# A change to a kernel

A Trainium2 kernel in raw Bass. Each change is traced through the code before it is run; then its result is given, and at the end why.

## The inputs

From the reference program:

~~~python
kernel_name = 'mk_vit_tower_cls_d1_tok_img768_r4_720362'
~~~

The reference program's inputs, by name, type and shape:

~~~text
x: float32 [16, 3, 96, 96]
cls_tok: float32 [1, 1, 192]
L0_tok_W_emb: float32 [768, 192]
L0_tok_b_emb: float32 [192]
L0_tok_pos_embedding: float32 [1, 37, 192]
L0_tok_cls_token: float32 [1, 1, 192]
L0_attn_qkv_w: float32 [576, 192]
L0_attn_out_w: float32 [192, 192]
L0_attn_anchor_q: float32 [1, 12, 192]
L0_attn_w_local: float32 []
L0_attn_w_stride: float32 []
L0_attn_w_global: float32 []
L0_ffn_Wg: float32 [192, 8]
L0_ffn_W1: float32 [8, 192, 768]
L0_ffn_b1: float32 [8, 768]
L0_ffn_W2: float32 [8, 768, 192]
L0_ffn_b2: float32 [8, 192]
~~~

## The kernel

This version passes the check below. Parts that the changes do not touch are left out, as marked.

~~~python
from contextlib import ExitStack
import numpy as np
import concourse.bass as bass
from concourse import mybir
F32 = mybir.dt.float32
F32R = mybir.dt.float32r
I32 = mybir.dt.int32
U32 = mybir.dt.uint32
ALU = mybir.AluOpType
ACT = mybir.ActivationFunctionType
AX = mybir.AxisListType
IMAGES = 16
CH, SIDE, PATCH = 3, 96, 16
GRID = SIDE // PATCH
D = 192
SEQ = GRID * GRID + 2
TOK = IMAGES * SEQ
PER = 3
GTOK = PER * SEQ
GROUPS = -(-IMAGES // PER)
HALF = D // 2
HEADS, HD = 12, 16
# ... lines 23 to 29 left out
KCH = CH * PATCH * PATCH // 128
E, DF = 8, 768
FCH = DF // 128
TOP = 2
SLOTS = 128
REGION = -(-TOK // SLOTS)
# ... lines 36 to 42 stand in the diff
HEAD = 128
TAIL = D - HEAD
DIRECT = GROUPS - 3
REPEATS = ((0, 1, 2), (3, 4, 5), (6, 7))
# ... lines 47 to 52 stand in the diff
def group(g):
    n = min(PER, IMAGES - PER * g)
    return g * GTOK, n * SEQ, n
CONSTS = {
    "ident": (128, 128),
    "band": (GTOK + 1, GTOK),
    "blk": (HALF, HALF),
    "ablk": (HA, HALF),
    "vmask": (GTOK, 2 * PER),
    "strided": (GTOK, GTOK),
    "tri": (GTOK, E * E),
# ... lines 64 to 70 stand in the diff
    "tile": (1, EXTRA * E),
}
OFF = {}
_at = 0
for _n, (_p, _c) in CONSTS.items():
    OFF[_n] = _at
    _at += _c
CONST_COLS = _at
def constants():
    c = np.zeros((128, CONST_COLS), np.float32)
    def put(name, a):
        p, n = CONSTS[name]
        c[:p, OFF[name]:OFF[name] + n] = a.reshape(p, n)
    put("ident", np.eye(128))
    j, s = np.arange(GTOK)[:, None], np.arange(GTOK)[None, :]
    same = j // SEQ == s // SEQ
    band = same & (j >= s - WIN // 2) & (j < s + WIN - WIN // 2)
    pos = np.arange(GTOK) % SEQ
    padded = np.maximum(0, WIN // 2 - pos) + np.maximum(0, pos + (WIN - WIN // 2) - SEQ)
    put("band", np.concatenate([band, padded[None]], 0))
    h = np.arange(HALF) // HD
    put("blk", h[:, None] == h[None, :])
    put("ablk", (np.arange(HA) // ANCH)[:, None] == h[None, :])
    img = (np.arange(GTOK) // SEQ)[:, None] == np.arange(PER)[None, :]
    strided = img & ((np.arange(GTOK) % SEQ % STRIDE) == 0)[:, None]
    put("vmask", np.stack([strided, img], 1))
    put("strided", same & ((np.arange(GTOK) % SEQ % STRIDE) == 0)[:, None])
    e = np.arange(E)
    put("tri", np.broadcast_to((e[:, None] > e[None, :])[None], (GTOK, E, E)))
# ... lines 100 to 107 stand in the diff
    put("tile", np.broadcast_to(np.arange(EXTRA)[:, None], (EXTRA, E)))
    return c
# ... lines 110 to 116 stand in the diff
            def sb(name, shape, dt=F32):
                return stack.enter_context(nc.sbuf_tensor(name, shape, dt))
            return sb
        def sem(name):
            return ctx.enter_context(nc.semaphore(name))
        ps = [ctx.enter_context(nc.psum_tensor(f"ps{i}", [128, 512], F32)) for i in range(8)]
        sb = pool(ctx)
# ... lines 124 to 131 left out
        row = sb("row", [GTOK, GROUPS, TOP, ROW])
        blank = sb("blank", [SLOTS, ROW])
# ... lines 134 to 143 left out
        topi = sb("topi", [GTOK, GROUPS, E], U32)
        sel = sb("sel", [GTOK, GROUPS, TOP, E])
        both = sb("both", [GTOK, GROUPS, E])
        run = sb("run", [GTOK, GROUPS + 1, E])
        pick = sb("pick", [GTOK, TOP, E])
        index = sb("index", [GTOK, GROUPS, TOP], U32)
# ... lines 150 to 158 left out
        sb = pool(attn)
# ... lines 160 to 170 left out
        xhT = sb("xhT", [HALF, 2, TOK])
        xn = sb("xn", [GTOK, GROUPS, D])
        emb = ExitStack()
        sb = pool(emb)
# ... lines 175 to 180 left out
        xT = sb("xT", [128, KCH, TOK])
        wemb = sb("wemb", [128, KCH, D])
        emb.close()
        sb = pool(attn)
# ... lines 185 to 199 left out
        qas = sb("qas", [HA, 2, 2, GTOK])
        reca = sb("reca", [HA, 2, 2, PER])
        attn.close()
        w2_ahead.close()
        moe = ctx.enter_context(ExitStack())
        sb = pool(moe)
# ... lines 206 to 212 stand in the diff
        ge = sb("ge", [1, 2, EXTRA, E])
        tabf = sb("tabf", [1, 2, EXTRA])
        tab = sb("tab", [1, 2, EXTRA], I32)
        xs = sb("xs", [SLOTS, NS, ROW + TAIL])
        xhi = sb("xhi", [128, 2, 2, SLOTS], F32R)
        xlo = sb("xlo", [128, 2, SLOTS], F32R)
# ... lines 219 to 225 stand in the diff
        ident = const("ident")
        blk = const("blk")
        ablk = const("ablk")
        band = const("band")
        vmask = const("vmask")
        tri = const("tri")
        strided = const("strided")
        before = const("before")
# ... lines 234 to 242 left out
        wg_in = sem("wg_in")
        w1_in = sem("w1_in")
        b1_in = sem("b1_in")
        bias_out = sem("bias_out")
        bias_in = sem("bias_in")
        dup_in = [sem(f"dup_in{i}") for i in range(len(REPEATS))]
# ... lines 249 to 256 stand in the diff
        pe_base = sem("pe_base")
        pe_weights_turned = sem("pe_weights_turned")
        pe_embedded = sem("pe_embedded")
        pe_xhat_turned = sem("pe_xhat_turned")
        pe_qk = sem("pe_qk")
        pe_v = sem("pe_v")
# ... lines 263 to 272 left out
        pe_logits = sem("pe_logits")
        pe_places = sem("pe_places")
        pe_counts = sem("pe_counts")
        pe_combine_turned = sem("pe_combine_turned")
        pe_out_bias = sem("pe_out_bias")
        pe_tile_turned = sem("pe_tile_turned")
# ... lines 279 to 284 stand in the diff
        dv_posb_zero = sem("dv_posb_zero")
        dv_class_zero = sem("dv_class_zero")
        dv_one = sem("dv_one")
        dv_patch_rows = sem("dv_patch_rows")
        dv_patches = sem("dv_patches")
        dv_band_diff = sem("dv_band_diff")
# ... lines 291 to 308 left out
        dv_row = sem("dv_row")
        dv_combine = sem("dv_combine")
        dv_count = sem("dv_count")
        dv_tab = sem("dv_tab")
        dv_first = sem("dv_first")
        dv_w1_low = sem("dv_w1_low")
# ... lines 315 to 320 stand in the diff
        ac_anchor_exp = sem("ac_anchor_exp")
        ac_base = sem("ac_base")
        ac_root = sem("ac_root")
        ac_weights = sem("ac_weights")
        ac_anchor_sum = sem("ac_anchor_sum")
        ac_xhat_turned = sem("ac_xhat_turned")
# ... lines 327 to 339 left out
        ac_hidden = sem("ac_hidden")
        ac_hidden_turned = sem("ac_hidden_turned")
        ac_answers = sem("ac_answers")
# ... lines 343 to 345 left out
        gp_blank = sem("gp_blank")
        gp_own = sem("gp_own")
        gp_route_zero = sem("gp_route_zero")
        gp_bias_split = sem("gp_bias_split")
        gp_vexp_zero = sem("gp_vexp_zero")
        gp_blocks_zero = sem("gp_blocks_zero")
# ... lines 352 to 357 stand in the diff
                "p b (i w) -> p w i b", w=GRID)[:, 3 * wh:3 * wh + 3]
        def patch_rows(c, wh):
            return xr[:, 3 * wh:3 * wh + 3, c * PATCH:(c + 1) * PATCH, :]
        def image_rows(c, wh):
            return ximg[:, c, :, 3 * PATCH * wh:3 * PATCH * (wh + 1)].rearrange("p y (w x) -> p w y x", x=PATCH)
        def load_rows(engine, c, i):
            engine.dma_start(ximg[i * IMAGES:(i + 1) * IMAGES, c].rearrange("p y w -> p (y w)"),
                             x.rearrange("b c (i y) w -> c i b (y w)", y=PATCH)[c, i]).then_inc(x_in[c], 16)
        def turned(u):
            return ps[u % 4][:, 0:3 * ROWS].rearrange("p (w i b) -> p w i b", w=3, b=IMAGES)
        def own_columns(g, kind, imgs):
            return qx[:, g % 2, kind].rearrange("p i (b x) -> p i b x", x=GTOK + SEQ)[:, :, 0:imgs, 0:SEQ]
        def xhat_bank(g):
            return ps[7] if g >= 4 else ps[g % 2]
# ... lines 372 to 377 stand in the diff
            engine.wait_ge(pe_weights_turned, 6)
            engine.wait_ge(pe_base, 1)
        def embedding_over(engine):
            engine.wait_ge(pe_embedded, GROUPS)
        def attention_over(engine):
            engine.wait_ge(pe_heads, GROUPS)
        @block.sync
        def _(sp):
# ... lines 386 to 403 left out
            sp.dma_start(b1s[:], b1).then_inc(b1_in, 16)
            sp.dma_start(w1s[TAIL:END, :, 1, :], b1.partition_broadcast(END - TAIL)).then_inc(b1_in, 16)
            for e in range(0, E, 2):
                sp.dma_start(w1s[:, e:e + 2, 0], w1[e:e + 2, 0:HEAD].rearrange("e p f -> p e f")).then_inc(w1_in, 16)
                sp.dma_start(w1s[0:TAIL, e:e + 2, 1], w1[e:e + 2, HEAD:D].rearrange("e p f -> p e f")).then_inc(w1_in, 16)
# ... lines 409 to 415 stand in the diff
                load_w2(e)
            sp.wait_ge(gp_bias_split, 2)
            sp.wait_ge(b1_in, 32)
            sp.dma_start(halves[0], b1hi[:].bitcast(F32)).then_inc(bias_out, 16)
            sp.dma_start(halves[1], b1lo[:].bitcast(F32)).then_inc(bias_out, 16)
            sp.wait_ge(bias_out, 32)
            sp.dma_start(w1s[TAIL:TAIL + 1, :, 1, :], halves[0:1]).then_inc(bias_in, 16)
            sp.dma_start(w1s[BIAS_LO:END, :, 1, :], halves[1:2]).then_inc(bias_in, 16)
            attention_over(sp)
            for e in range(AHEAD, E):
                load_w2(e)
            def repeat_high(e):
                sp.wait_ge(ac_w1_high, e + 1)
                batch = [e in b for b in REPEATS].index(True)
                sp.dma_start(w1hi[TAIL:128, e, 1, :].bitcast(F32), w1hi[0:TAIL, e, 1, :].bitcast(F32)).then_inc(dup_in[batch], 16)
            for e in REPEATS[0]:
                repeat_high(e)
            sp.wait_ge(sent_in, 16 * TOP * GROUPS)
            def load_tile(j):
                if j < E:
                    source = sent[j * REGION]
                else:
                    place_of = sp.value_load(tab[0:1, 1, j - E:j - E + 1], min_val=0, max_val=EMPTY)
                    source = sent[bass.ds(place_of, 1)].rearrange("r p c -> (r p) c")
                sp.dma_start(xs[:, j % NS, 0:D], source[:, 0:D]).then_inc(xs_in[j % NS], 16)
                sp.dma_start(xs[:, j % NS, D:], source[:, HEAD:]).then_inc(xs_in[j % NS], 16)
            for j in range(NS):
# ... lines 443 to 464 stand in the diff
                for _ in range(count):
                    pe.matmul(bank[:, 0:128], ones[:], ones[:], start=True, stop=True)
            def hold_clock_aside(bank, count):
                for _ in range(count):
                    pe.matmul(bank[96:128, 0:128], ones[:, 0:32], ones[:], start=True, stop=True)
# ... lines 470 to 486 left out
            def embed_part(g, k):
                t0, n, _ = group(g)
                ins = pe.matmul(ps[6 + g % 2][0:n, 0:D], xT[:, k, t0:t0 + n], wemb[:, k, :],
                                start=(k == 0), stop=(k == KCH - 1))
                if k == KCH - 1:
                    ins.then_inc(pe_embedded, 1)
# ... lines 493 to 511 left out
            for k, part in enumerate((posa, posb)):
                last = pe.matmul(ps[5][0:GTOK, 0:D], const("repeat"), part[:], start=(k == 0), stop=(k == 1))
# ... lines 514 to 545 left out
            def xhat_turn(g):
                t0, n, _ = group(g)
# ... lines 548 to 561 left out
            def project_qkv(g):
                t0, n, _ = group(g)
# ... lines 564 to 572 left out
                for i in range(2):
                    last = pe.matmul(ps[2][0:n, 0:2 * D], xhT[:, i, t0:t0 + n], wT[:, i, 0:2 * D],
                                     start=(i == 0), stop=(i == 1))
                last.then_inc(pe_qk, 1)
                for i in range(2):
                    last = pe.matmul(ps[3][0:n, 0:D], xhT[:, i, t0:t0 + n], wT[:, i, 2 * D:3 * D],
                                     start=(i == 0), stop=(i == 1))
                last.then_inc(pe_v, 1)
            def project_out(g):
                t0, n, _ = group(g)
# ... lines 583 to 587 left out
            def outputs(g, i):
                t0, n, imgs = group(g)
# ... lines 590 to 599 left out
                for a in range(2):
                    for r in range(PAIRS):
                        hh = i * HH + 2 * r + a
                        pe.matmul(ps[7][TW * r:TW * (r + 1), i * GTOK:i * GTOK + w], vexp[0:n, g % 2, hh, :],
                                  at[0:n, g % 2, hh, 0:w], start=(a == 0), stop=False, skip_group_check=True)
                for kind in range(2):
                    for b in range(imgs):
                        last = pe.matmul(o, kvb[:, g % 2, i, kind * PER + b, :],
                                         qx[:, g % 2, kind, i, b * GTOK:b * GTOK + w],
                                         start=False, stop=(kind == 1 and b == imgs - 1), skip_group_check=True)
                if i == 1:
                    last.then_inc(pe_heads, 1)
            def key_sums(g):
                t0, n, _ = group(g)
# ... lines 614 to 620 left out
            def turn_keys(g):
                t0, n, _ = group(g)
# ... lines 623 to 627 left out
            def turn_queries(g):
                t0, n, imgs = group(g)
# ... lines 630 to 645 left out
            def through_anchors(g):
                t0, n, imgs = group(g)
# ... lines 648 to 672 left out
            def scores(g, m):
                t0, n, _ = group(g)
# ... lines 675 to 684 left out
            def from_anchors(g):
                t0, n, _ = group(g)
# ... lines 687 to 691 left out
            def x2_turn(g):
                t0, n, _ = group(g)
# ... lines 694 to 697 left out
                for i in range(2):
                    last = pe.transpose(ps[1][0:HALF, i * GTOK:i * GTOK + n],
                                        row[0:n, g, 0, i * HALF:(i + 1) * HALF], ident[0:n, 0:n])
                last.then_inc(pe_x2_turned, 1)
            def logits(g):
                t0, n, _ = group(g)
# ... lines 704 to 708 left out
            def places(g):
                t0, n, _ = group(g)
# ... lines 711 to 716 left out
            def turn_combine(gs):
                pe.wait_ge(dv_combine, gs[-1] + 1)
                if gs[0] == 0:
# ... lines 720 to 722 left out
                for g in gs:
                    n = group(g)[1]
                    last = pe.transpose(ps[5][0:E, (g - gs[0]) * GTOK:(g - gs[0]) * GTOK + n], comb[0:n, g, :], ident[0:n, 0:n])
                last.then_inc(pe_combine_turned, 1)
            def output_biases(gs):
                pe.wait_ge(ac_combine_turned, 1 if gs[0] == 0 else 2)
                if gs[0] == 0:
# ... lines 730 to 733 left out
                for g in gs:
                    t0, n, _ = group(g)
                    pe.matmul(ps[(6, 7, 4)[g // 2]][0:n, (g % 2) * 256:(g % 2) * 256 + D], cT[:, t0:t0 + n], b2s[:],
# ... lines 737 to 814 left out
            def turn_tokens(j):
                pe.wait_ge(xs_in[j % NS], 32 * (j // NS + 1))
                if j >= 2:
                    pe.wait_ge(dv_x_low, j - 1)
                pe.transpose(ps[j % 2][:, 0:SLOTS], xs[:, j % NS, 0:HEAD], ident)
                pe.transpose(ps[j % 2][:, SLOTS:2 * SLOTS],
                             xs[:, j % NS, HEAD:D + TAIL],
                             ident).then_inc(pe_tile_turned, 1)
            def of_expert(weights, expert):
                return weights[:, bass.ds(expert, 1)].rearrange("p e f -> p (e f)")
            def hidden(j, expert):
                pe.wait_ge(ac_x_high, j + 1)
                pe.wait_ge(dv_x_low, j + 1)
                for c in range(2):
                    if j >= 1:
                        pe.wait_ge(dv_hidden if c else ac_hidden, j)
                    cols = slice(c * PASS, (c + 1) * PASS)
# ... lines 832 to 840 left out
            def turn_hidden(j):
# ... lines 842 to 844 left out
                for c in range(2):
                    pe.wait_ge(dv_hidden if c else ac_hidden, j + 1)
# ... lines 847 to 850 left out
            def answers(j, expert):
                if j >= 2:
                    pe.wait_ge(ac_answers, j - 1)
                pe.wait_ge(ac_hidden_turned, j + 1)
                pe.wait_ge(dv_hidden_turned, j + 1)
                for k in range(FCH):
                    last = pe.matmul(ps[6 + j % 2][:, 0:D], hidT[:, k, :],
# ... lines 858 to 863 stand in the diff
            pe.wait_ge(gp_own, 1)
            pe.wait_ge(bias_in, 32)
            experts = {}
            for j in range(TILES + 1):
                if j < E:
                    pe.wait_ge(ac_w1_high, j + 1)
# ... lines 870 to 874 left out
                elif j < TILES:
# ... lines 876 to 878 left out
                if j < TILES:
                    hidden(j, experts[j])
                if j == 1:
                    pe.wait_ge(w2_in, 16 * E)
                if j >= 1:
                    answers(j - 1, experts[j - 1])
                if j + 2 < TILES:
                    turn_tokens(j + 2)
                if j == 0:
# ... lines 888 to 893 stand in the diff
            def link(ins):
                links[0] += 1
                ins.then_inc(dv, 1)
                ve.wait_ge(dv, links[0])
            ve.memset(ones[:], 1.0).then_inc(dv_one, 1)
            ve.memset(posb[0:1, :], 0.0).then_inc(dv_posb_zero, 1)
# ... lines 900 to 903 left out
            def anchor_features():
# ... lines 905 to 907 left out
                ve.scalar_tensor_tensor(anc[3][:], anc[0][:], 0.0, anc[2][:], ALU.max, ALU.add).then_inc(dv_anchors, 1)
# ... lines 909 to 920 left out
            def blend():
                ve.wait_ge(ac_band_exp, 1)
                link(ve.tensor_reduce(wv[:, 3:4], wv[:, 0:3], AX.X, ALU.add))
# ... lines 924 to 934 left out
            def embedded(g):
                n = group(g)[1]
                ve.wait_ge(pe_embedded, g + 1)
                ve.tensor_tensor(h[0:n, g, :], ps[6 + g % 2][0:n, 0:D], hbase[0:n, :], ALU.add).then_inc(dv_embedded, 1)
# ... lines 939 to 948 left out
            def features(g):
                t0, n, _ = group(g)
# ... lines 951 to 960 left out
                link(ve.scalar_tensor_tensor(qtok[0:n, g % 2, :], src[:, 0:D], 0.0, qkexp[0:n, 0:D], ALU.max, ALU.add))
                ve.scalar_tensor_tensor(ktok[0:n, g % KS, :], src[:, D:2 * D], 0.0, qkexp[0:n, D:2 * D],
                                        ALU.max, ALU.add).then_inc(dv_features, 1)
            def scaled_queries(g):
                t0, n, _ = group(g)
# ... lines 966 to 968 left out
                ve.tensor_tensor(prod[0:n, 0:2, :], ps[4][0:n, 0:2 * D].rearrange("p (a c) -> p a c", a=2),
                                 qtok[0:n, g % 2, :].unsqueeze(1).broadcast_to([n, 2, D]), ALU.mult).then_inc(dv_key_sums, 1)
                ve.wait_ge(dv, links[0])
                ve.wait_ge(dv_key_sums, g + 1)
                link(ve.tensor_reduce(den[0:n], prod[0:n].rearrange("p a (h d) -> p a h d", d=HD), AX.X, ALU.add))
                link(ve.tensor_scalar(den[0:n], den[0:n], EPS_DEN, None, ALU.max))
                link(ve.reciprocal(den[0:n], den[0:n]))
                link(ve.tensor_tensor(den[0:n], den[0:n], wvn[0:n, 0:3].unsqueeze(2).broadcast_to([n, 3, HEADS]), ALU.mult))
                if g >= 2:
                    ve.wait_ge(pe_queries_turned, 2 * (g - 1))
                ve.tensor_tensor(qsc[0:n, g % 2].rearrange("p a (h d) -> p a h d", d=HD),
                                 qtok[0:n, g % 2, :].rearrange("p (h d) -> p h d", d=HD).unsqueeze(1).broadcast_to([n, 3, HEADS, HD]),
                                 den[0:n].unsqueeze(3).broadcast_to([n, 3, HEADS, HD]), ALU.mult).then_inc(dv_queries, 1)
            def image_key_sums(g):
                t0, n, imgs = group(g)
                ve.wait_ge(ac_keys_turned, g + 1)
                ve.tensor_reduce(ksum[:, g, :, 0:imgs], kT[:, g % 3, :, 0:n].rearrange("p i (b s) -> p i b s", s=SEQ),
                                 AX.X, ALU.add).then_inc(dv_image_sums, 1)
            def over_anchors(g):
                t0, n, imgs = group(g)
# ... lines 989 to 995 left out
                for i in range(2):
                    ve.tensor_tensor(qas[:, g % 2, i, 0:n].rearrange("p (b s) -> p b s", s=SEQ),
                                     ps[0][0:HA, i * GTOK:i * GTOK + n].rearrange("p (b s) -> p b s", s=SEQ),
                                     r[:, i, :].unsqueeze(2).broadcast_to([HA, imgs, SEQ]), ALU.mult).then_inc(dv_anchored, 1)
            def own_blocks(g, i):
# ... lines 1001 to 1006 left out
                for r in range(PAIRS):
                    c = slice(TW * r, TW * (r + 1))
                    last = ve.tensor_tensor(
                        kvb[c, g % 2, i, :, c].rearrange("p (k b) c -> p k b c", b=PER)[:, :, 0:imgs],
                        ps[5][c, 0:2 * PER * TW].rearrange("p (k b c) -> p k b c", b=PER, c=TW)[:, :, 0:imgs],
                        blk[c, c].unsqueeze(1).unsqueeze(1).broadcast_to([TW, 2, imgs, TW]), ALU.mult)
                last.then_inc(dv_keys_values, 1)
            def windows(g, m):
                t0, n, _ = group(g)
                ve.wait_ge(pe_scores, 4 * g + m + 1)
                ve.tensor_tensor(at[0:n, g % 2, 3 * m:3 * m + 3, 0:n],
                                 ps[6][0:n, 0:3 * n].rearrange("p (a s) -> p a s", a=3),
                                 band[0:n, 0:n].unsqueeze(1).broadcast_to([n, 3, n]), ALU.mult).then_inc(dv_windows, 1)
            def residual(g):
                t0, n, _ = group(g)
                ve.wait_ge(pe_projected, g + 1)
                ve.tensor_tensor(h[0:n, g, :], ps[0][0:n, 0:D], h[0:n, g, :], ALU.add).then_inc(dv_h2, 1)
                ve.wait_ge(dv_h2, g + 1)
                moments(g, n, h[0:n, g, :])
            def tokens_out(g):
                n = group(g)[1]
                normalise(g, n, h[0:n, g, :], row[0:n, g, 0, 0:D], 1).then_inc(dv_x2, 1)
# ... lines 1029 to 1038 left out
            def route(g, found):
# ... lines 1040 to 1048 left out
                link(ve.tensor_tensor(sel[0:n, g], topi[0:n, g, 0:TOP].unsqueeze(2).broadcast_to([n, TOP, E]),
                                      const("order")[0:n, :].unsqueeze(1).broadcast_to([n, TOP, E]), ALU.is_equal))
                ve.tensor_tensor(both[0:n, g, :], sel[0:n, g, 0, :], sel[0:n, g, 1, :], ALU.add).then_inc(dv_both, 1)
                ve.wait_ge(dv_both, 2 * g + 1)
                ve.tensor_tensor(run[:, g + 1, :], run[:, g, :], both[:, g, :], ALU.add).then_inc(dv_both, 1)
# ... lines 1054 to 1059 left out
            def shares(g):
                n = group(g)[1]
                ve.wait_ge(ac_weight_exp, g + 1)
                link(ve.tensor_scalar(share[0:n, g, 1:2], share[0:n, g, 0:1], 1.0, None, ALU.add))
                link(ve.reciprocal(row[0:n, g, 0, D:D + 1], share[0:n, g, 1:2]))
                ve.wait_ge(gp_row, g + 1)
                link(ve.tensor_tensor(row[0:n, g, 1, D:D + 1], row[0:n, g, 0, D:D + 1], share[0:n, g, 0:1], ALU.mult))
            def send(g, placed):
                n = group(g)[1]
                choose = ve.tensor_tensor(pick[0:n], sel[0:n, g], placed.unsqueeze(1).broadcast_to([n, TOP, E]), ALU.mult)
# ... lines 1070 to 1074 left out
                with nc.allow_low_precision(reason="row numbers: whole, one term of each sum is not zero"):
                    ve.tensor_reduce(index[0:n, g, :], pick[0:n], AX.X, ALU.add).then_inc(dv_row, 1)
# ... lines 1077 to 1081 left out
            def combine(g):
                n = group(g)[1]
                link(ve.tensor_scalar(part[0:n], sel[0:n, g, 0, :], row[0:n, g, 0, D:D + 1], None, ALU.mult))
                ve.scalar_tensor_tensor(comb[0:n, g, :], sel[0:n, g, 1, :], row[0:n, g, 1, D:D + 1], part[0:n],
                                        ALU.mult, ALU.add).then_inc(dv_combine, 1)
                ve.wait_ge(dv_combine, g + 1)
# ... lines 1088 to 1156 left out
            attention_over(ve)
            link(ve.tensor_scalar(xend[TAIL:BIAS_LO], ones[TAIL:BIAS_LO, 0:2].unsqueeze(2).broadcast_to([BIAS_LO - TAIL, 2, SLOTS]),
                                  0.0, None, ALU.mult))
            for r in (TAIL, BIAS_LO):
                link(ve.tensor_copy(xend[r:r + 1], ones[r:r + 1, 0:2].unsqueeze(2).broadcast_to([1, 2, SLOTS])))
            def weights_low(e):
                ve.wait_ge(ac_w1_high, e + 1)
                ve.tensor_tensor(w1lo[:, e, 0], w1s[:, e, 0], w1hi[:, e, 0].bitcast(F32), ALU.subtract)
                ve.tensor_tensor(w1lo[0:TAIL, e, 1], w1s[0:TAIL, e, 1], w1hi[0:TAIL, e, 1].bitcast(F32),
# ... lines 1166 to 1172 left out
            link(ve.tensor_tensor(full[:], counts[:].unsqueeze(2).broadcast_to([1, E, REGION - 1]),
                                  const("full").rearrange("p (e r) -> p e r", e=E), ALU.is_gt))
            link(ve.tensor_reduce(count, full[:], AX.X, ALU.add))
            link(ve.tensor_tensor(ge[:, 0, 0:E, :], count.unsqueeze(1).broadcast_to([1, E, E]),
                                  tri[0:1].rearrange("p (a b) -> p a b", a=E), ALU.mult))
            link(ve.tensor_reduce(start, ge[:, 0, 0:E, :], AX.X, ALU.add))
            link(ve.tensor_tensor(end, start, count, ALU.add))
            link(ve.tensor_scalar(rest, count, -1.0, float(REGION), ALU.mult, ALU.add))
            number = const("tile").rearrange("p (j e) -> p j e", e=E)
            link(ve.tensor_tensor(ge[:, 0], number, end.unsqueeze(1).broadcast_to([1, EXTRA, E]), ALU.is_ge))
            link(ve.tensor_tensor(ge[:, 1], ge[:, 0], rest.unsqueeze(1).broadcast_to([1, EXTRA, E]), ALU.mult))
            link(ve.tensor_reduce(tabf[:], ge[:], AX.X, ALU.add))
            link(ve.tensor_tensor(tabf[:, 1, :], tabf[:, 1, :], number[:, :, 0], ALU.add))
            link(ve.tensor_scalar(tabf[:, 0, :], tabf[:, 0, :], float(E - 1), None, ALU.min))
            link(ve.tensor_scalar(tabf[:, 1, :], tabf[:, 1, :], 1.0, float(EMPTY), ALU.add, ALU.min))
            ve.tensor_copy(tab[:], tabf[:]).then_inc(dv_tab, 1)
            def tokens_low(j):
                ve.wait_ge(ac_x_high, j + 1)
                if j >= 2:
                    ve.wait_ge(pe_hidden, 2 * (j - 1))
# ... lines 1193 to 1204 stand in the diff
                if j >= 1:
                    ve.wait_ge(pe_hidden_turned, 2 * j)
                ve.tensor_scalar(hid[:, PASS:DF], ps[3][:, 0:PASS], 0.0, None, ALU.max).then_inc(dv_hidden, 1)
                if j + 2 < TILES:
                    tokens_low(j + 2)
                ve.wait_ge(pe_hidden_turned, 2 * j + 2)
                if j >= 1:
                    ve.wait_ge(pe_answers, j)
# ... lines 1213 to 1218 stand in the diff
            for c in range(CH):
                for i in range(GRID):
                    if i % 3 == 2:
                        load_rows(ac, c, i)
            ac.wait_ge(dv_one, 1)
            ac.activation(lead[:], ones[0:1, 0:1], ACT.Exp)
            ac.wait_ge(dv_class_zero, 1)
            for c in range(CH):
                ac.wait_ge(x_in[c], 16 * GRID)
                ac.activation(patch_rows(c, 1), image_rows(c, 1), ACT.Copy).then_inc(ac_patch_rows, 1)
                for k in (2 * c, 2 * c + 1):
                    ac.wait_ge(pe_patch_turned, 2 * k + 2)
                    ac.activation(patches_of(1, k), turned(2 * k + 1), ACT.Copy).then_inc(ac_patches, 1)
# ... lines 1232 to 1236 left out
            ac.activation(hbase[:], ps[5][0:GTOK, 0:D], ACT.Copy).then_inc(ac_base, 1)
            ac.wait_ge(dv_eps, 1)
            def root(g, layer):
                t0, n, _ = group(g)
                ac.wait_ge(dv_moments, GROUPS * layer + g + 1)
                ac.activation(rstd[0:n, g:g + 1], mv[0:n, g, 1:2], ACT.Sqrt, bias=epsv[0:n, :]).then_inc(ac_root, 1)
            def xhat_out(g):
                t0, n, _ = group(g)
                ac.wait_ge(pe_xhat_turned, g + 1)
                ac.activation(xhT[:, :, t0:t0 + n],
                              xhat_bank(g)[0:HALF, 0:2 * GTOK].rearrange("p (i t) -> p i t", i=2)[:, :, 0:n],
                              ACT.Copy).then_inc(ac_xhat_turned, 1)
            def weights_out(m):
                i, r3 = m // 2, m % 2
                ac.wait_ge(pe_weights_turned, m + 1)
                ac.activation(wT[:, i, 288 * r3:288 * (r3 + 1)], ps[2 + m][0:HALF, 0:288], ACT.Copy).then_inc(ac_weights, 1)
# ... lines 1253 to 1261 left out
            def anchors_out():
                ac.wait_ge(pe_weights_turned, 5)
                ac.activation(woT[:].rearrange("p i c -> p (i c)"), ps[4][0:HALF, 0:2 * D], ACT.Copy).then_inc(ac_weights, 1)
                ac.wait_ge(pe_weights_turned, 6)
                ac.activation(aqs[:], ps[5][0:GTOK, 160:160 + D], ACT.Copy).then_inc(ac_anchor_sum, 1)
                ac.activation(aq[:].rearrange("p i c -> p (i c)"), ps[5][0:HALF, 0:2 * HA], ACT.Copy).then_inc(ac_weights, 1)
            def heads_out(g):
                t0, n, _ = group(g)
# ... lines 1270 to 1272 left out
                ac.activation(oT[:, g % 2, :, 0:n],
                              ps[7][0:HALF, 0:2 * GTOK].rearrange("p (i t) -> p i t", i=2)[:, :, 0:n], ACT.Copy).then_inc(ac_heads, 1)
            def spread(g):
                t0, n, imgs = group(g)
# ... lines 1277 to 1280 left out
                for hh in range(HH):
                    ins = ac.activation(qlb[:, g % 2, :, hh, 0:n], turned_q, ACT.Copy, scale=blk[:, hh * HD:hh * HD + 1])
                ins.then_inc(ac_local_queries, 1)
                if g >= 2:
                    ac.wait_ge(pe_heads, g - 1)
                ac.activation(own_columns(g, 0, imgs), by_image(ps[2][0:HALF, 2 * GTOK:4 * GTOK], n, imgs), ACT.Copy).then_inc(ac_strided_queries, 1)
# ... lines 1287 to 1289 left out
                ac.activation(qgT[:, g % 2, :, 0:n],
                              ps[1][0:HALF, 0:2 * GTOK].rearrange("p (i t) -> p i t", i=2)[:, :, 0:n], ACT.Copy).then_inc(ac_global_queries, 1)
            def weight(g):
                t0, n, _ = group(g)
# ... lines 1294 to 1296 left out
            def x2_out(g):
                t0, n, _ = group(g)
# ... lines 1299 to 1301 left out
                ac.activation(x2T[:, g % 2, :, 0:n],
                              ps[1][0:HALF, 0:2 * GTOK].rearrange("p (i t) -> p i t", i=2)[:, :, 0:n],
                              ACT.Copy).then_inc(ac_x2_turned, 1)
            ac.wait_ge(dv_qx_zero, 1)
            patches_over(ac)
            def combine_out(c):
                lo, hi = 4 * c * GTOK, (4 * GTOK, TOK)[c]
                ac.wait_ge(pe_combine_turned, c + 1)
                ac.activation(cT[:, lo:hi], ps[5][0:E, 0:hi - lo], ACT.Copy).then_inc(ac_combine_turned, 1)
            def weights_high(e):
                ac.activation(w1hi[:, e, 0], w1s[:, e, 0], ACT.Copy)
                ac.activation(w1hi[0:TAIL, e, 1], w1s[0:TAIL, e, 1], ACT.Copy).then_inc(ac_w1_high, 1)
            for t in range(GROUPS + 5):
                if 0 <= t - 1 < GROUPS:
                    t0, n, _ = group(t - 1)
# ... lines 1317 to 1319 left out
                    ac.activation(kT[:, (t - 1) % 3, :, 0:n],
                                  ps[3][0:HALF, 0:2 * GTOK].rearrange("p (i t) -> p i t", i=2)[:, :, 0:n], ACT.Copy).then_inc(ac_keys_turned, 1)
# ... lines 1322 to 1332 left out
                if t == GROUPS + 3:
                    attention_over(ac)
# ... lines 1335 to 1343 left out
                if 0 <= t - 3 < GROUPS:
                    g = t - 3
                    t0, n, imgs = group(g)
# ... lines 1347 to 1349 left out
                    ac.activation(own_columns(g, 1, imgs), by_image(ps[0][0:HALF, 0:2 * GTOK], n, imgs), ACT.Copy).then_inc(ac_from_anchors, 1)
                if 0 <= t - 6 < GROUPS - 3:
                    weight(t - 6)
                if t < GROUPS:
                    t0, n, _ = group(t)
# ... lines 1355 to 1361 left out
                    ac.activation(vtok[0:n, t % 3, :], ps[3][0:n, 0:D], ACT.Copy).then_inc(ac_v, 1)
# ... lines 1363 to 1374 left out
            weights_high(4)
            def tokens_high(j):
                ac.wait_ge(pe_tile_turned, j + 1)
                if j >= 2:
                    ac.wait_ge(pe_hidden, 2 * (j - 1))
                ac.activation(xhi[:, j % 2], ps[j % 2][:, 0:2 * SLOTS].rearrange("p (i t) -> p i t", i=2), ACT.Copy)
# ... lines 1381 to 1389 stand in the diff
            tokens_high(0)
            tokens_high(1)
            for j in range(TILES):
                ac.wait_ge(pe_hidden, 2 * j + 1)
                if j >= 1:
                    ac.wait_ge(pe_hidden_turned, 2 * j - 1)
                ac.activation(hid[:, 0:PASS], ps[2][:, 0:PASS], ACT.Relu).then_inc(ac_hidden, 1)
                if j >= 1:
                    weigh(j - 1)
                if j + 2 < TILES:
# ... lines 1400 to 1405 left out
                ac.activation(hidT[:, 0:3, :].rearrange("p k t -> p (k t)"), ps[4][:, 0:PASS], ACT.Copy).then_inc(ac_hidden_turned, 1)
            weigh(TILES - 1)
        @block.gpsimd
        def _(po):
            linked = {}
            for k, w in enumerate((w_loc, w_str, w_glo)):
                po.dma_start(wv[:, k:k + 1], w.partition_broadcast(GTOK)).then_inc(wv_in, 16)
            for i in range(2):
                po.dma_start(anc[0][:, i, :], anchor_q.rearrange("o a (b d) -> (o a b) d", d=HD)[i * HA:(i + 1) * HA, :]).then_inc(anc_in, 16)
            def link(ins, signal=gp):
                linked[id(signal)] = linked.get(id(signal), 0) + 1
                ins.then_inc(signal, 1)
                po.wait_ge(signal, linked[id(signal)])
            po.wait_ge(dv_anchors, 2)
            po.wait_ge(consts_in, 16)
            for i in range(2):
                link(po.tensor_tensor(aqT[:, i], anc[3][:, i, :].unsqueeze(1).broadcast_to([HA, HH, HD]),
# ... lines 1423 to 1433 stand in the diff
            po.wait_ge(b1_in, 32)
            link(po.tensor_copy(b1hi[:], b1s[:]), gp_bias_split)
            link(po.tensor_tensor(b1lo[:], b1s[:], b1hi[:].bitcast(F32), ALU.subtract), gp_bias_split)
            def copy_row(g):
                n = group(g)[1]
                po.wait_ge(dv_x2, g + 1)
                link(po.tensor_copy(row[0:n, g, 1, 0:D], row[0:n, g, 0, 0:D]), gp_row)
            def scatter(g):
                n = group(g)[1]
                po.wait_ge(dv_row, g + 1)
                for k in range(TOP):
                    po.indirect_dma_start(sent.rearrange("r p c -> (r p) c"),
                                          bass.IndirectOffsetOnAxis(ap=index[0:n, g, k:k + 1], axis=0),
                                          row[0:n, g, k, :], None).then_inc(sent_in, 16)
            patches_over(po)
            for g in range(GROUPS):
                t0, n, imgs = group(g)
                if g >= 4:
                    copy_row(g - 4)
                po.wait_ge(ac_v, g + 1)
                if g >= 2:
                    po.wait_ge(pe_keys_values, 2 * (g - 1))
                for i in range(2):
                    v = vtok[0:n, g % 3, i * HALF:(i + 1) * HALF].rearrange("p (r c) -> p r c", c=TW)
                    link(po.tensor_tensor(vm[0:n, g % 2, i], v.unsqueeze(2).broadcast_to([n, PAIRS, 2 * PER, TW]),
                                          vmask[0:n, :].unsqueeze(1).unsqueeze(3).broadcast_to([n, PAIRS, 2 * PER, TW]),
                                          ALU.mult), gp_masked_values)
                if g == 0:
                    turning_over(po)
                    embedding_over(po)
                    link(po.memset(kvb[:], 0.0), gp_blocks_zero)
                    link(po.memset(vexp[:], 0.0), gp_vexp_zero)
                if g >= 2:
                    po.wait_ge(pe_heads, g - 1)
                for a in range(2):
                    link(po.tensor_copy(
                        vexp[0:n, g % 2].rearrange("p (r a) c -> p r a c", a=2)[:, :, a, a * HD:(a + 1) * HD],
                        vtok[0:n, g % 3].rearrange("p (r c) -> p r c", c=TW)[:, :, a * HD:(a + 1) * HD]), gp_head_values)
            po.wait_ge(sent_blank, 16)
            copy_row(2)
            scatter(0)
            copy_row(3)
            scatter(1)
            copy_row(4)
            scatter(2)
            scatter(3)
# ... lines 1480 to 1493 stand in the diff
def kernel(**inputs):
    import concourse.bacc as bacc
    from concourse.bass_utils import run_bass_kernel_spmd
    nc = bacc.Bacc("TRN2", target_bir_lowering=False, num_devices=1)
    arrays, args = {}, []
    for name in _INS:
        a = np.ascontiguousarray(inputs[name])
        arrays[f"in_{name}"] = a
        args.append(nc.dram_tensor(f"in_{name}", a.shape, mybir.dt.from_np(a.dtype), kind="ExternalInput").ap())
    arrays["in_constants"] = constants()
    args.append(nc.dram_tensor("in_constants", (128, CONST_COLS), F32, kind="ExternalInput").ap())
    args.append(nc.dram_tensor("out", (IMAGES, SEQ, D), F32, kind="ExternalOutput").ap())
# ... lines 1506 to 1508 left out
~~~

## The check

Each version is built for the chip and then run in the instruction-level simulator with its race detector on. The run must end, and the outputs must be finite and agree with the reference within bounds. A version can fail by a data race, a semaphore race, a deadlock, NaN or inf, wrong values, a read of memory that it has not written, or a refusal by the build. The simulator fills memory that was never written with NaN and refuses most reads of bytes that still belong to an earlier tile. The race detector takes semaphore waits and drains, with what follows from them, as order. Queue order serves between TensorE's matmuls and transposes, except in the row-tile case below; on another engine it does not order a compute instruction's write after an earlier compute instruction's read, whatever the distance. It also counts as data races, when nothing orders them, two engines on one PSUM bank and 32-partition quadrant, reads included; two matmuls from different row tiles of one tiling mode into one bank and quadrant; and two Pool instructions in which different Q7 cores both read or both write the same 16 partitions, the cores being counted from each operand's start partition. A wait on an engine's compute instruction covers its earlier compute instructions. Most reads of SBUF or PSUM bytes last written under another tensor's name are refused, padding included.

## Change 1, to the kernel above

~~~diff
--- before.py
+++ after.py
@@ -36,7 +36,7 @@
 EXTRA = (TOP * TOK - 1) // SLOTS
 TILES = E + EXTRA
 EMPTY = E * REGION
-ROW = D + 2
+ROW = D + 3
 PASS = DF // 2
 AHEAD = 4
 WARM = 30
@@ -47,6 +47,9 @@
 BIAS_LO = 96
 END = BIAS_LO + 1
 NS = 6
+NY = 4
+LAST = 2
+OPEN = TILES - LAST
 EPS_LN = 1e-5
 EPS_DEN = 1e-6
 ROWS = IMAGES * GRID
@@ -64,7 +67,7 @@
     "order": (GTOK, E),
     "before": (GTOK, GTOK),
     "region": (1, E),
-    "number": (128, GROUPS + 1),
+    "number": (128, GROUPS * TOP + 1),
     "repeat": (SEQ, GTOK),
     "expert": (1, E),
     "full": (1, E * (REGION - 1)),
@@ -100,8 +103,9 @@
     put("order", np.broadcast_to(e, (GTOK, E)))
     put("before", j < s)
     put("region", e * REGION * SLOTS)
-    put("number", np.concatenate([np.arange(128)[:, None] + np.arange(GROUPS) * GTOK,
-                                  np.arange(128)[:, None] + TOK], 1))
+    put("number", np.concatenate([(np.arange(128)[:, None, None] + np.arange(GROUPS)[:, None] * GTOK
+                                   + np.arange(TOP) * TOK).reshape(128, GROUPS * TOP),
+                                  np.arange(128)[:, None] + TOP * TOK], 1))
     put("repeat", np.arange(SEQ)[:, None] == (np.arange(GTOK) % SEQ)[None, :])
     put("expert", e)
     put("full", e[:, None] * REGION * SLOTS + np.arange(1, REGION)[None, :] * SLOTS)
@@ -110,7 +114,7 @@
 def build(nc, x, cls_tok, w_emb, b_emb, pos_emb, cls0, qkv_w, out_w, anchor_q, w_loc, w_str, w_glo,
           wg, w1, b1, w2, b2, consts, out):
     sent = nc.dram_tensor("sent", (EMPTY + 1, SLOTS, ROW), F32).ap()
-    sums = nc.dram_tensor("sums", (TOK + SLOTS, D), F32).ap()
+    given = nc.dram_tensor("given", (TOP * TOK + SLOTS, D), F32).ap()
     halves = nc.dram_tensor("halves", (2, E, DF), F32).ap()
     with ExitStack() as ctx:
         def pool(stack):
@@ -206,7 +210,7 @@
         w2s = sb("w2s", [128, E, FCH, D])
         w1hi = sb("w1hi", [128, E, 2, DF], F32R)
         cT = sb("cT", [E, TOK])
-        first = sb("first", [GTOK, GROUPS, D])
+        final = sb("final", [GTOK, GROUPS, D])
         counts = sb("counts", [1, E])
         full = sb("full", [1, E, REGION - 1])
         tiles = sb("tiles", [1, 4, E])
@@ -219,7 +223,9 @@
         xend = sb("xend", [END, 2, SLOTS], F32R)
         hid = sb("hid", [SLOTS, DF])
         hidT = sb("hidT", [128, FCH, SLOTS])
-        ys = sb("ys", [SLOTS, 2, D])
+        ys = sb("ys", [SLOTS, NY, D])
+        tokens = sb("tokens", [SLOTS, TOK])
+        place = sb("place", [SLOTS, LAST, TOK])
         def const(name):
             p, n = CONSTS[name]
             return cst[:p, OFF[name]:OFF[name] + n]
@@ -249,8 +255,9 @@
         w2_in = sem("w2_in")
         sent_blank = sem("sent_blank")
         sent_in = sem("sent_in")
-        sums_in = sem("sums_in")
-        added = sem("added")
+        given_blank = sem("given_blank")
+        given_in = [sem(f"given_in{i}") for i in range(NY)]
+        taken_in = sem("taken_in")
         xs_in = [sem(f"xs_in{i}") for i in range(NS)]
         out_done = sem("out_done")
         pe_patch_turned = sem("pe_patch_turned")
@@ -279,6 +286,7 @@
         pe_hidden = sem("pe_hidden")
         pe_hidden_turned = sem("pe_hidden_turned")
         pe_answers = sem("pe_answers")
+        pe_last_sums = sem("pe_last_sums")
         dv = sem("dv")
         dv_qx_zero = sem("dv_qx_zero")
         dv_eps = sem("dv_eps")
@@ -315,6 +323,8 @@
         dv_x_low = sem("dv_x_low")
         dv_hidden = sem("dv_hidden")
         dv_hidden_turned = sem("dv_hidden_turned")
+        dv_placed = sem("dv_placed")
+        dv_final = sem("dv_final")
         ac_patch_rows = sem("ac_patch_rows")
         ac_patches = sem("ac_patches")
         ac_band_exp = sem("ac_band_exp")
@@ -352,6 +362,7 @@
         gp_masked_values = sem("gp_masked_values")
         gp_head_values = sem("gp_head_values")
         gp_row = sem("gp_row")
+        gp_tokens = sem("gp_tokens")
         block = ctx.enter_context(nc.Block())
         def patches_of(wh, k):
             return xT[:, k, :].rearrange("p (b s) -> p b s", s=SEQ)[:, :, 2:SEQ].rearrange(
@@ -372,6 +383,11 @@
         def by_image(bank, n, imgs):
             return bank.rearrange("p (i t) -> p i t", i=2)[:, :, 0:n].rearrange("p i (b s) -> p i b s", s=SEQ)
         w1lo = w1s[:].bitcast(F32R)
+        def given_landed(engine, j):
+            engine.wait_ge(given_in[j % NY], 16 * (j // NY + 1))
+        def last_bank(g):
+            bank, c = ((0, 0), (1, 0), (2, 0), (3, 0), (7, 0), (7, 256))[g]
+            return ps[bank][0:group(g)[1], c:c + D]
         def patches_over(engine):
             engine.wait_ge(pe_patch_turned, 2 * KCH)
         def turning_over(engine):
@@ -409,7 +425,8 @@
             sp.wait_ge(gp_blank, 1)
             sp.dma_start(sent.rearrange("r p c -> p r c"),
                          blank[:].unsqueeze(1).broadcast_to([SLOTS, EMPTY + 1, ROW])).then_inc(sent_blank, 16)
-            sp.dma_start(sums[TOK:], blank[:, 0:D]).then_inc(sums_in, 16)
+            sp.dma_start(given[0:TOP * TOK].rearrange("(p r) c -> p r c", p=64),
+                         blank[0:64, 0:D].unsqueeze(1).broadcast_to([64, TOP * TOK // 64, D])).then_inc(given_blank, 16)
             def load_w2(e):
                 sp.dma_start(w2s[:, e], w2[e].rearrange("(k p) c -> p k c", p=128)).then_inc(w2_in, 16)
             for e in range(AHEAD):
@@ -443,22 +460,30 @@
                 load_tile(j)
             for e in REPEATS[1]:
                 repeat_high(e)
-            for g in range(GROUPS):
-                t0, n, _ = group(g)
-                sp.wait_ge(dv_first, g + 1)
-                sp.dma_start(sums[t0:t0 + n, :], first[0:n, g, :]).then_inc(sums_in, 16)
             for e in REPEATS[2]:
                 repeat_high(e)
             sp.wait_ge(dv_tab, 1)
             for j in range(NS, TILES):
                 sp.wait_ge(pe_tile_turned, j - NS + 1)
-                sp.wait_ge(added, 16 * (j - NS + 1))
+                given_landed(sp, j - NS)
                 load_tile(j)
-            sp.wait_ge(added, 16 * TILES)
+            for j in range(OPEN - NY, OPEN):
+                given_landed(sp, j)
+            sp.wait_ge(dv_combine, GROUPS)
+            sp.wait_ge(sent_in, 16 * TOP * GROUPS)
+            full_groups = (GROUPS - 1) * GTOK
+            for k in range(TOP):
+                of = given[k * TOK:(k + 1) * TOK]
+                for lo, hi in ((0, 96), (96, GTOK)):
+                    sp.dma_start(row[lo:hi, 0:GROUPS - 1, k, 0:D],
+                                 of[0:full_groups].rearrange("(g p) c -> p g c", p=GTOK)[lo:hi]).then_inc(taken_in, 16)
+                sp.dma_start(row[0:TOK - full_groups, GROUPS - 1, k, 0:D], of[full_groups:]).then_inc(taken_in, 16)
             flat = out.rearrange("b s d -> (b s) d")
-            sp.dma_start(flat.rearrange("(q r) c -> q (r c)", q=IMAGES),
-                         sums[0:TOK].rearrange("(q r) c -> q (r c)", q=IMAGES)).then_inc(out_done, 16)
-            sp.wait_ge(out_done, 16)
+            for g in range(GROUPS):
+                t0, n, _ = group(g)
+                sp.wait_ge(dv_final, g + 1)
+                sp.dma_start(flat[t0:t0 + n], final[0:n, g, :]).then_inc(out_done, 16)
+            sp.wait_ge(out_done, 16 * GROUPS)
         @block.tensor
         def _(pe):
             def hold_clock(bank, count):
@@ -858,6 +883,18 @@
                                      of_expert(w2s[:, :, k, :], expert),
                                      start=(k == 0), stop=(k == FCH - 1))
                 last.then_inc(pe_answers, 1)
+            def last_sums(m):
+                pe.wait_ge(ac_answers, OPEN + m + 1)
+                if m == 0:
+                    pe.wait_ge(dv_placed, LAST)
+                    pe.wait_ge(ac_hidden, TILES)
+                    pe.wait_ge(dv_hidden, TILES)
+                for g in range(GROUPS):
+                    t0, n, _ = group(g)
+                    ins = pe.matmul(last_bank(g), place[:, m, t0:t0 + n], ys[:, (OPEN + m) % NY, :],
+                                    start=(m == 0 and g < GROUPS - 1), stop=(m == LAST - 1), skip_group_check=True)
+                    if m == LAST - 1:
+                        ins.then_inc(pe_last_sums, 1)
             pe.wait_ge(dv_count, 1)
             turn_tokens(0)
             turn_tokens(1)
@@ -888,6 +925,9 @@
                     pe.wait_ge(dv_first, GROUPS)
                 if j < TILES:
                     turn_hidden(j)
+                if j == TILES - 1:
+                    last_sums(0)
+            last_sums(1)
         @block.vector
         def _(ve):
             links = [0]
@@ -1193,12 +1233,16 @@
                 ve.tensor_tensor(xlo[:, j % 2, :], ps[j % 2][:, 0:SLOTS], xhi[:, j % 2, 0].bitcast(F32), ALU.subtract)
                 ve.tensor_tensor(xhi[TAIL:128, j % 2, 1, :], ps[j % 2][TAIL:128, SLOTS:2 * SLOTS],
                                  xhi[TAIL:128, j % 2, 1].bitcast(F32), ALU.subtract).then_inc(dv_x_low, 1)
+            def placed(j):
+                ve.wait_ge(xs_in[j % NS], 32 * (j // NS + 1))
+                ve.tensor_scalar(place[:, j - OPEN, :], tokens[:], xs[:, j % NS, D + TAIL + 2:D + TAIL + 3], None,
+                                 ALU.is_equal).then_inc(dv_placed, 1)
             tokens_low(0)
             tokens_low(1)
             for g in range(GROUPS):
                 t0, n, _ = group(g)
                 ve.wait_ge(pe_out_bias, 2 * (g // 2) + 2)
-                ve.tensor_tensor(first[0:n, g, :], ps[(6, 7, 4)[g // 2]][0:n, (g % 2) * 256:(g % 2) * 256 + D],
+                ve.tensor_tensor(h[0:n, g, :], ps[(6, 7, 4)[g // 2]][0:n, (g % 2) * 256:(g % 2) * 256 + D],
                                  h[0:n, g, :], ALU.add).then_inc(dv_first, 1)
             for j in range(TILES):
                 ve.wait_ge(pe_hidden, 2 * j + 2)
@@ -1213,6 +1257,22 @@
                 ve.tensor_copy(hidT[:, 3:6, :].rearrange("p k t -> p (k t)"), ps[5][:, 0:PASS]).then_inc(dv_hidden_turned, 1)
                 if j + 2 < E:
                     weights_low(j + 2)
+                if j == E:
+                    ve.wait_ge(gp_tokens, 1)
+                if j >= TILES - LAST - 1 and j < TILES - 1:
+                    placed(j + 1)
+            n = group(GROUPS - 1)[1]
+            ve.wait_ge(taken_in, 16 * 3 * TOP)
+            ve.wait_ge(dv_first, GROUPS)
+            whole = (slice(0, GTOK), slice(0, GROUPS - 1)), (slice(0, n), slice(GROUPS - 1, GROUPS))
+            for k in range(TOP):
+                for p, gs in whole:
+                    last = ve.tensor_tensor(h[p, gs, :], h[p, gs, :], row[p, gs, k, 0:D], ALU.add)
+                link(last)
+            for g in range(GROUPS):
+                n = group(g)[1]
+                ve.wait_ge(pe_last_sums, GROUPS if g >= GROUPS - 2 else g + 1)
+                ve.tensor_tensor(final[0:n, g, :], last_bank(g), h[0:n, g, :], ALU.add).then_inc(dv_final, 1)
         @block.scalar
         def _(ac):
             ac.dma_start(cst[:, 0:128], consts[:, 0:128]).then_inc(ident_in, 16)
@@ -1381,9 +1441,9 @@
                 ac.activation(xend[0:TAIL, j % 2, :], ps[j % 2][0:TAIL, SLOTS:2 * SLOTS], ACT.Copy).then_inc(ac_x_high, 1)
             def weigh(j):
                 ac.wait_ge(pe_answers, j + 1)
-                if j >= 2:
-                    ac.wait_ge(added, 16 * (j - 1))
-                ac.activation(ys[:, j % 2, :], ps[6 + j % 2][:, 0:D], ACT.Copy,
+                if j >= NY:
+                    given_landed(ac, j - NY)
+                ac.activation(ys[:, j % NY, :], ps[6 + j % 2][:, 0:D], ACT.Copy,
                               scale=xs[:, j % NS, D + TAIL:D + TAIL + 1]).then_inc(ac_answers, 1)
             weights_high(5)
             combine_out(1)
@@ -1423,11 +1483,12 @@
                                       ablk.rearrange("p (a d) -> p a d", d=HD), ALU.mult), gp_anchors)
             link(po.memset(ktok[96:GTOK + 1], 1.0), gp_ktok_one)
             link(po.memset(blank[:, 0:D + 1], 0.0))
-            link(po.tensor_copy(blank[:, D + 1:ROW].bitcast(U32), const("number")[:, GROUPS:GROUPS + 1]), gp_blank)
+            link(po.memset(blank[:, D + 2:ROW], -1.0))
+            link(po.tensor_copy(blank[:, D + 1:D + 2].bitcast(U32), const("number")[:, GROUPS * TOP:GROUPS * TOP + 1]), gp_blank)
             link(po.tensor_copy(own[:], const("expert")), gp_own)
-            for g in range(GROUPS):
-                link(po.tensor_copy(row[:, g, :, D + 1].bitcast(U32),
-                                    const("number")[0:GTOK, g:g + 1].broadcast_to([GTOK, TOP])))
+            number = const("number")[0:GTOK, 0:GROUPS * TOP].rearrange("p (g k) -> p g k", k=TOP)
+            link(po.tensor_copy(row[:, :, :, D + 1].bitcast(U32), number))
+            link(po.tensor_copy(row[:, :, :, D + 2], number[:, :, 0].unsqueeze(2).broadcast_to([GTOK, GROUPS, TOP])))
             link(po.memset(both[:], 0.0), gp_route_zero)
             link(po.memset(run[:, 0, :], 0.0), gp_route_zero)
             link(po.tensor_copy(run[0:1, 0, :], const("region")), gp_route_zero)
@@ -1480,14 +1541,18 @@
             copy_row(5)
             scatter(4)
             scatter(5)
-            po.wait_ge(sums_in, 16 * (GROUPS + 1))
-            for j in range(TILES):
+            po.wait_ge(given_blank, 16)
+            attention_over(po)
+            po.iota(tokens[:], [[1, TOK]], base=0, channel_multiplier=0,
+                    allow_small_or_imprecise_dtypes=True).then_inc(gp_tokens, 1)
+            for j in range(OPEN):
                 po.wait_ge(ac_answers, j + 1)
-                if j >= 1:
-                    po.wait_ge(added, 16 * j)
-                po.indirect_dma_start(sums, bass.IndirectOffsetOnAxis(ap=xs[:, j % NS, D + TAIL + 1:].bitcast(U32), axis=0),
-                                      ys[:, j % 2, :], None, compute_op=ALU.add).then_inc(added, 16)
-            po.wait_ge(added, 16 * TILES)
+                if j >= NY:
+                    given_landed(po, j - NY)
+                po.indirect_dma_start(given, bass.IndirectOffsetOnAxis(ap=xs[:, j % NS, D + TAIL + 1:D + TAIL + 2].bitcast(U32), axis=0),
+                                      ys[:, j % NY, :], None, bounds_check=TOP * TOK - 1, oob_is_err=False).then_inc(given_in[j % NY], 16)
+            for j in range(OPEN - NY, OPEN):
+                given_landed(po, j)
 _INS = ["x", "cls_tok", "L0_tok_W_emb", "L0_tok_b_emb", "L0_tok_pos_embedding", "L0_tok_cls_token",
         "L0_attn_qkv_w", "L0_attn_out_w", "L0_attn_anchor_q", "L0_attn_w_local", "L0_attn_w_stride",
         "L0_attn_w_global", "L0_ffn_Wg", "L0_ffn_W1", "L0_ffn_b1", "L0_ffn_W2", "L0_ffn_b2"]
~~~

### Trace

1. Hunks in order.
   - Constants: `ROW` 194 to 195; `NY=4`, `LAST=2`, `OPEN=15` (`TILES` = 8+9 = 17).
   - `number` grows from 7 to 13 columns.
   - DRAM `sums` becomes `given`, 1216+128 rows.
   - SBUF: `first` becomes `final`; `ys` gets 4 slots; `tokens` and `place` are new.
   - Semaphores: `given_blank`, `given_in[4]`, `taken_in`, `pe_last_sums`, `dv_placed`, `dv_final`, `gp_tokens` are new; `sums_in` and `added` go.
   - Helpers `given_landed` and `last_bank` (banks 0,1,2,3,7,7).
   - SP: blanking of `given`, reload waits, read-back into `row`, six output DMAs.
   - PE: `last_sums`.
   - DVE: `placed`, `h` updated in place, final sums.
   - ACT: `weigh` over four slots.
   - Pool: columns D+1 and D+2 of `row` and `blank`, an iota, plain bounded scatters.

2. Column layout. `source[:, HEAD:]` is 195-128 = 67 columns and `xs[:, slot, D:]` is 259-192 = 67. The weight is at 256, the row number at 257, the token at 258. These match `D + TAIL`, `D + TAIL + 1:D + TAIL + 2` and `D + TAIL + 2`. The layout agrees.

3. Are the numbers right? `number` is p + 114g + 608k, shape (128,6,2), reshaped to 12 columns, plus a last column p + 1216. Token (g,p) choice k goes to row 114g+p+608k, unique over 0..1215. D+2 takes `number[:, :, 0]`, the bare token. `blank` has zeros to column D, p + 1216 in D+1 and -1 in D+2, each write linked, and `gp_blank` on the last covers the earlier ones. All 195 columns are written before `sent` is filled or scattered.

4. Blanking: 64 partitions × 19 rows = 1216 rows. Pool waits `given_blank` 16 before any scatter. A blank slot has index p + 1216, above `bounds_check` 1215, so with `oob_is_err=False` it is dropped. Can scatters in flight together touch the same row? Each row number belongs to one (token, choice), so duplicates within or across tiles do not arise; the scatters to `sent` have the same shape with no wait between them. Closed by the unique numbers.

5. Slots of `ys`. j=0..3 need no wait. j=4: ACT waits `given_in[0]` 16, tile 0. j=11: `given_in[3]` 32, tile 7. j=16: `given_in[0]` 64, tile 12. Could two scatters fill one semaphore together? Pool itself waits tile j-4 before issuing j, so one DMA per semaphore is in flight. SP's ending waits for 11..14 ask 48, 64, 64, 64; the issued counts are 3, 4, 4, 4 DMAs. They match and cover all fifteen.

6. Reloading `xs`. For j=6..16 SP waits tile j-6, at most 10, which is below 15, so no wait names a scatter that never comes. The landed scatter follows `ac_answers`, hence also the read of the weight; `pe_tile_turned` covers the transposes. Tiles 15 and 16 stand in slots 3 and 4 and are not reloaded, so `placed` reads them safely after `xs_in` 96.

7. `tokens`: Pool waits `attention_over` and already has `dv_row` for group 5, so the old attention bytes are finished with. The iota writes all 128×608. DVE waits `gp_tokens` at j=8, before `placed(15)` at j=14 and `placed(16)` at j=15. `place` is written whole under its own name. Float values up to 607 are exact.

8. `last_sums(0)`, at PE j=16. Banks 0 and 1: `hidden(16)` waited `ac_x_high` 17 and `dv_x_low` 17, so their readers are done. Banks 2 and 3: `ac_hidden` 17 and `dv_hidden` 17. Bank 7 held `answers(15)`, read by `weigh(15)`; `ac_answers` 16 closes it. `answers(16)` and `weigh(16)` use bank 6, which `last_bank` does not name.

9. Is the missing start of group 5 a fault? Group 4 has start=True on bank 7 with 114 partitions, so four quadrants. The Trainium skill's PSUM page says this clears written-bits over the whole bank in those quadrants. Group 5 follows on columns 256..447 and 38 partitions, finds clear bits and overwrites. With m=1 every group accumulates; between the passes only bank 6 is written. The flags give the right sums, and `skip_group_check` is set.

10. Operands: lhsT `place[:, m, t0:t0+n]` is [128,n], rhs `ys` [128,192], output [n,192], all fp32, within one bank. `ys` slots are 15%4=3 and 16%4=0, as `weigh` writes them. Blank slots have weight 0 and token -1, adding nothing. Rows of `given` belonging to tiles 15 and 16 stay zero, so nothing is counted twice.

11. A cycle? PE at j=16 needs `weigh(15)`, which needs `answers(15)`, issued earlier in that trip. `dv_placed` 2 comes from DVE's trip 15. `answers(16)` needs the hidden copies of tile 16, which depend on `turn_hidden(16)`, issued before `last_sums(0)`. `weigh(16)` then frees `last_sums(1)`. DVE waits `taken_in` only after its loop; SP's reads need scatters up to 14 and `dv_combine` 6. No cycle.

12. Overwriting `row`. Who still reads columns 0..191? The scatters: `sent_in` 192. `copy_row` on Pool: linked before the scatters. The x2 transposes: they precede the logits and routing from which `dv_combine` follows. `combine` reads column D, which the DMA does not touch. The DMAs cover partitions 0..95 and 96..113 for groups 0..4, and 38 partitions for group 5, three per k, six in all: 96, the value DVE waits for. SP's data in `given` is ordered by step 5.

13. `h` in place. DVE queue order does not protect a write after an earlier read, so the old reads in `normalise` need a chain. `dv_x2` leads to the transposes, logits and routing, on which DVE's later work depends, up to `pe_out_bias`. That closes it. Then `dv_first` 6 precedes k=0 and `link(last)` separates k=0, k=1 and the final sums, covering both instructions of each k. The slices are [114,5,192] and [38,1,192], all written.

14. Final sums. DVE waits g+1 for banks 0..3 and 6 for groups 4 and 5, so PE is not writing bank 7 while DVE reads it; one PSUM input each. SP's output DMAs wait `dv_final` g+1; 6×16 ends `out_done`. The removed `sums_in` and `dv_first` waits guarded buffers that no longer exist.

15. Space grows by about 1536+2432+4864+100 bytes per partition, near 9 KB. The visible late-phase tensors come to roughly 195 to 200 KB against 208 KiB, but several allocations are left out and the total cannot be formed.

16. Weighing: no fault was found. The riskiest new access is group 5 in bank 7 without start, closed by group 4's `start=(m == 0 and g < GROUPS - 1)` just before it. The next is the read-back into `row`, closed by `sent_in` and `dv_combine`. What remains is the unseen space total and the builder's view of the bounded scatter. The forecast is a pass.

Verdict before the run: it passes the check (chance of passing: 84 in 100).

### Result

The version passed the check.

## Why change 1 passed

A near version failed with a data race:

~~~text
RaceCondition: Single-core race (core 0)
WRITE(given) without proper synchronization with prior op WRITE(given) that updates given_in3 to 32, but this WRITE only waited on given_in3 >= 16. Both are SDMA packets (numbered per (queue, engine) ring, over the whole run, in the order their producers registered them): prior is packet #24 on SWDGE queue 0 (qPoolDynamic) engine 15; current is packet #25 on SWDGE queue 0 (qPoolDynamic) engine 15: same ring (engine 15), but no packet from #24 up to (not including) #25 carries DMB or WB, and a bit on the later packet itself orders nothing before it. Remedy: DMB or WB on the earlier packet (or o [cut]
[cut]
~~~

From that version to this one:

~~~diff
--- before.py
+++ after.py
@@ -1551,5 +1551,5 @@
                     given_landed(po, j - NY)
                 po.indirect_dma_start(given, bass.IndirectOffsetOnAxis(ap=xs[:, j % NS, D + TAIL + 1:D + TAIL + 2].bitcast(U32), axis=0),
-                                      ys[:, j % NY, :], None).then_inc(given_in[j % NY], 16)
+                                      ys[:, j % NY, :], None, bounds_check=TOP * TOK - 1, oob_is_err=False).then_inc(given_in[j % NY], 16)
             for j in range(OPEN - NY, OPEN):
                 given_landed(po, j)
~~~

The easiest place to break is the plain scatter into `given`, because up to four tiles' scatters are in flight. `given_landed(po, j - NY)` orders only tile j-4 before tile j, so neighbouring tiles must write disjoint rows. Real rows do: `number` gives p + 114g + 608k, unique over 0..1215. Blank slots carry p + 1216, which is above `bounds_check=TOP * TOK - 1` = 1215. With `oob_is_err=False` they write nothing.

The near version lacks those two arguments, so its blank slots write rows p + 1216 from several tiles. Its message names a prior write that takes given_in3 to 32. That is tile 7, since slot 3 serves tiles 3, 7 and 11. The current write had waited only for 16, so it comes after tile 7's own issue and before tile 11's wait: tile 8, 9 or 10, likely 8. The message adds that the shared ring does not order these two writes.

The deciding rule is in the message and in the Trainium skill's DMA page: sharing one queue or engine does not order two DMAs that write the same bytes. SP reads back only rows below 1216, so the near version's clash falls in a row whose contents no printed line uses. What that version does on a chip is not run.

The other new accesses hold too. Group 5 uses bits cleared by group 4's start, and the read-back into `row` waits for `sent_in` 192 and `dv_combine` 6.

The trace in hindsight. Step 4 decided it: p + 1216 against a bound of 1215 drops the blank slots, and the remaining row numbers are unique. The recount of step 5 agrees: the closing waits are 48, 64, 64 and 64, for 3, 4, 4 and 4 scatters. The result settles for this build and simulator the two doubts of step 16: the space fits and the bounded scatter is accepted. Step 13 rested partly on left-out lines for `normalise` and the routing chain, and step 15 on left-out allocations. Step 12's claim about the x2 transposes preceding routing also leans on left-out waits.

To carry over. When an accumulating scatter serialized by waits becomes several plain scatters in flight, check that every index is unique across the tiles in flight, padding slots included, or that the bounds check drops the padding.
